# Start-up reordering in the DLRM kernel: constant memsets on the Vector engine and the order of top-layer weight loads and hand-fetched rows on the sync queue

A Trainium2 kernel in raw Bass, reviewed for correctness before it was run.

## The reference

~~~python
import numpy as np
import jax
import jax.numpy as jnp
def _softmax(x, axis=-1):
    return jax.nn.softmax(x, axis=axis)
def _gelu(x):
    return jax.nn.gelu(x, approximate=True)
def _silu(x):
    return jax.nn.silu(x)
def _sigmoid(x):
    return jax.nn.sigmoid(x)
def _layernorm(x, axis=-1, eps=1e-05):
    m = jnp.mean(x, axis=axis, keepdims=True)
    v = jnp.var(x, axis=axis, keepdims=True)
    return (x - m) / jnp.sqrt(v + eps)
def _scatter_add(tgt, idx, src, axis=0):
    return tgt.at[idx].add(src)
def _segment_sum(src, seg, n):
    return jax.ops.segment_sum(src, seg, n)
kernel_name = 'mk_rec_standalone_d1_rec_r8_3bae86'
def setup_inputs(seed: int=0):
    np.random.seed(seed)
    _w = jnp.asarray
    def _rec_inputs():
        import jax
        import jax.numpy as jnp
        _rk = jax.random.key(seed)
        r_dense_features = -0.00338568 + 1.0005 * jax.random.normal(jax.random.fold_in(_rk, 1), (2048, 13), jnp.float32)
        r_sparse_features = jnp.stack([jax.random.randint(jax.random.fold_in(jax.random.fold_in(_rk, 2), 0), (2048,), 2, 12500, jnp.int32), jax.random.randint(jax.random.fold_in(jax.random.fold_in(_rk, 2), 1), (2048,), 1, 99999, jnp.int32), jax.random.randint(jax.random.fold_in(jax.random.fold_in(_rk, 2), 2), (2048,), 0, 12500, jnp.int32), jax.random.randint(jax.random.fold_in(jax.random.fold_in(_rk, 2), 3), (2048,), 5, 12500, jnp.int32), jax.random.randint(jax.random.fold_in(jax.random.fold_in(_rk, 2), 4), (2048,), 20, 99993, jnp.int32), jax.random.randint(jax.random.fold_in(jax.random.fold_in(_rk, 2), 5), (2048,), 0, 99993, jnp.int32), jax.random.randint(jax.random.fold_in(jax.random.fold_in(_rk, 2), 6), (2048,), 2, 99999, jnp.int32), jax.random.randint(jax.random.fold_in(jax.random.fold_in(_rk, 2), 7), (2048,), 2, 99995, jnp.int32), jax.random.randint(jax.random.fold_in(jax.random.fold_in(_rk, 2), 8), (2048,), 0, 99999, jnp.int32), jax.random.randint(jax.random.fold_in(jax.random.fold_in(_rk, 2), 9), (2048,), 2, 99986, jnp.int32), jax.random.randint(jax.random.fold_in(jax.random.fold_in(_rk, 2), 10), (2048,), 4, 99999, jnp.int32), jax.random.randint(jax.random.fold_in(jax.random.fold_in(_rk, 2), 11), (2048,), 15, 99999, jnp.int32), jax.random.randint(jax.random.fold_in(jax.random.fold_in(_rk, 2), 12), (2048,), 0, 99989, jnp.int32), jax.random.randint(jax.random.fold_in(jax.random.fold_in(_rk, 2), 13), (2048,), 5, 99990, jnp.int32), jax.random.randint(jax.random.fold_in(jax.random.fold_in(_rk, 2), 14), (2048,), 2, 99996, jnp.int32), jax.random.randint(jax.random.fold_in(jax.random.fold_in(_rk, 2), 15), (2048,), 3, 99994, jnp.int32), jax.random.randint(jax.random.fold_in(jax.random.fold_in(_rk, 2), 16), (2048,), 0, 99998, jnp.int32), jax.random.randint(jax.random.fold_in(jax.random.fold_in(_rk, 2), 17), (2048,), 13, 99998, jnp.int32), jax.random.randint(jax.random.fold_in(jax.random.fold_in(_rk, 2), 18), (2048,), 10, 12498, jnp.int32), jax.random.randint(jax.random.fold_in(jax.random.fold_in(_rk, 2), 19), (2048,), 0, 99999, jnp.int32), jax.random.randint(jax.random.fold_in(jax.random.fold_in(_rk, 2), 20), (2048,), 0, 99995, jnp.int32), jax.random.randint(jax.random.fold_in(jax.random.fold_in(_rk, 2), 21), (2048,), 1, 99998, jnp.int32), jax.random.randint(jax.random.fold_in(jax.random.fold_in(_rk, 2), 22), (2048,), 1, 99997, jnp.int32), jax.random.randint(jax.random.fold_in(jax.random.fold_in(_rk, 2), 23), (2048,), 2, 99989, jnp.int32), jax.random.randint(jax.random.fold_in(jax.random.fold_in(_rk, 2), 24), (2048,), 6, 12500, jnp.int32), jax.random.randint(jax.random.fold_in(jax.random.fold_in(_rk, 2), 25), (2048,), 2, 99995, jnp.int32)], axis=1)
        return (r_dense_features, r_sparse_features)
    r_dense_features, r_sparse_features = _rec_inputs()
    def _L0_rec_setup():
        import jax, jax.numpy as jnp
        import numpy as np
        B = 2048
        NUM_DENSE = 13
        NUM_SPARSE = 26
        VOCAB = 12500
        EMB = 64
        MLP_DIMS = [512, 256, 64]
        TOP_OUT = 256
        TRIU_I, TRIU_J = np.triu_indices(NUM_SPARSE, k=1)
        key = jax.random.key(seed)
        ks = jax.random.split(key, 12)
        inp = {}
        inp['dense_features'] = jax.random.normal(ks[0], (B, NUM_DENSE), dtype=jnp.float32)
        inp['sparse_features'] = jax.random.randint(ks[1], (B, NUM_SPARSE), 0, VOCAB, dtype=jnp.int64)
        inp['tables'] = jax.random.normal(ks[2], (NUM_SPARSE, VOCAB, EMB), dtype=jnp.float32) * 0.01
        dims = [NUM_DENSE] + MLP_DIMS
        for li in range(3):
            fan_in = dims[li]
            inp[f'W{li}'] = jax.random.normal(ks[3 + li], (dims[li], dims[li + 1]), dtype=jnp.float32) / np.sqrt(fan_in)
            inp[f'b{li}'] = jnp.zeros((dims[li + 1],), dtype=jnp.float32)
        top_in = MLP_DIMS[-1] + NUM_SPARSE * (NUM_SPARSE - 1) // 2
        inp['Wt'] = jax.random.normal(ks[6], (top_in, TOP_OUT), dtype=jnp.float32) / np.sqrt(top_in)
        inp['bt'] = jnp.zeros((TOP_OUT,), dtype=jnp.float32)
        return inp
    _L0_rec_all = _L0_rec_setup()
    _L0_rec_in = {k: v for k, v in _L0_rec_all.items() if k in ('tables', 'W0', 'b0', 'W1', 'b1', 'W2', 'b2', 'Wt', 'bt')}
    del _L0_rec_all
    return {'r_dense_features': r_dense_features, 'r_sparse_features': r_sparse_features, 'L0_rec_tables': _L0_rec_in['tables'], 'L0_rec_W0': _L0_rec_in['W0'], 'L0_rec_b0': _L0_rec_in['b0'], 'L0_rec_W1': _L0_rec_in['W1'], 'L0_rec_b1': _L0_rec_in['b1'], 'L0_rec_W2': _L0_rec_in['W2'], 'L0_rec_b2': _L0_rec_in['b2'], 'L0_rec_Wt': _L0_rec_in['Wt'], 'L0_rec_bt': _L0_rec_in['bt']}
def reference(r_dense_features, r_sparse_features, L0_rec_tables, L0_rec_W0, L0_rec_b0, L0_rec_W1, L0_rec_b1, L0_rec_W2, L0_rec_b2, L0_rec_Wt, L0_rec_bt):
    import jax
    import jax.numpy as jnp
    def _L0_rec_ref(dense_features, sparse_features, tables, W0, b0, W1, b1, W2, b2, Wt, bt):
        import jax, jax.numpy as jnp
        import numpy as np
        B = 2048
        NUM_DENSE = 13
        NUM_SPARSE = 26
        VOCAB = 12500
        EMB = 64
        MLP_DIMS = [512, 256, 64]
        TOP_OUT = 256
        TRIU_I, TRIU_J = np.triu_indices(NUM_SPARSE, k=1)
        x = jax.nn.relu(dense_features @ W0 + b0)
        x = jax.nn.relu(x @ W1 + b1)
        dense_out = jax.nn.relu(x @ W2 + b2)
        emb = jax.vmap(lambda t, idx: t[idx], in_axes=(0, 1), out_axes=1)(tables, sparse_features)
        gram = jnp.einsum('bid,bjd->bij', emb, emb)
        interact = gram[:, TRIU_I, TRIU_J]
        features = jnp.concatenate([dense_out, interact], axis=1)
        return features @ Wt + bt
    y = _L0_rec_ref(r_dense_features, r_sparse_features, L0_rec_tables, L0_rec_W0, L0_rec_b0, L0_rec_W1, L0_rec_b1, L0_rec_W2, L0_rec_b2, L0_rec_Wt, L0_rec_bt)
    return y
_drawn_inputs = setup_inputs
def setup_inputs(seed=0):
    import zlib
    import numpy as np
    out = dict(_drawn_inputs(seed))
    spreads = {'L0_rec_b0': (0.0, 0.1),
     'L0_rec_b1': (0.0, 0.1),
     'L0_rec_b2': (0.0, 0.1),
     'L0_rec_bt': (0.0, 0.1)}
    factors = {'L0_rec_tables': 8.0}
    for name, (base, spread) in spreads.items():
        noise = np.random.default_rng([zlib.crc32(name.encode()), seed]).standard_normal(out[name].shape)
        drawn = base * np.exp(spread * noise) if base else spread * noise
        out[name] = jnp.asarray(drawn.astype(out[name].dtype))
    for name, factor in factors.items():
        out[name] = (out[name] * factor).astype(out[name].dtype)
    return out
~~~

## The kernel before

This version passed the check below.

~~~python
import concourse.bass as bass
from concourse import mybir
from contextlib import ExitStack
def bass_dlrm_forward(
    nc: bass.Bass,
    dense: bass.AP,
    sparse: bass.AP,
    tables: bass.AP,
    w0: bass.AP,
    b0: bass.AP,
    w1: bass.AP,
    b1: bass.AP,
    w2: bass.AP,
    b2: bass.AP,
    wt: bass.AP,
    bt: bass.AP,
    out: bass.AP,
):
    fp32 = mybir.dt.float32
    i32 = mybir.dt.int32
    u32 = mybir.dt.uint32
    ALU = mybir.AluOpType
    ACT = mybir.ActivationFunctionType
    P = 128
    B, ND = dense.shape
    F = sparse.shape[1]
    VOCAB, EMB = tables.shape[1], tables.shape[2]
    H0, H1, H2 = w0.shape[1], w1.shape[1], w2.shape[1]
    NO = wt.shape[1]
    US = 64
    NU = B // US
    NP = NU // 2
    UR = 4
    ROUNDS = NU // UR
    RS = UR * US
    NK = F // 2
    FP = 32
    SQ = P // FP
    NG = US // SQ
    HG = NG // 2
    NS = F // SQ + 1
    CHUNKS = [range(0, 8), range(8, 12), range(12, NK)]
    LAST = len(CHUNKS) - 1
    BANK = [0, 1, 0]
    BY_HAND = [4, 7, 10, 14, 17, 20, 23, 27, 30]
    LOADED = 32
    ROW = EMB * 4
    def col(t, g):
        return SQ * t + g - 2
    def first_slot(g):
        return 0 if col(0, g) > 0 else 1
    sparse_v = sparse.rearrange("(h s t) f -> s h t f", h=2, t=NP)
    out_v = out.rearrange("(m t) o -> m t o", t=NP)
    dense_v = dense.rearrange("(m t) d -> m t d", t=NP)
    tables_v = tables.rearrange("f v e -> (f v) e")
    tables_bytes = tables.rearrange("f v e -> (f v e)").bitcast(mybir.dt.uint8)
    ctx = ExitStack()
    with ctx:
        def sb(name, shape, dt=fp32):
            return ctx.enter_context(nc.sbuf_tensor(name, shape, dt))
        def pb(name, shape, dt=fp32):
            return ctx.enter_context(nc.psum_tensor(name, shape, dt))
        def sem(name):
            return ctx.enter_context(nc.semaphore(name))
        ident = sb("ident", [P, P])
        raw_idx = sb("raw_idx", [P, 2, NP, F], i32)
        wrap = sb("wrap", [P, NU, NK])
        capped = sb("capped", [P, NU, NK])
        wrapped = sb("wrapped", [P, NU, NK])
        field_base = sb("field_base", [P, 1, NK], i32)
        by_hand = sb("by_hand", [P, len(BY_HAND), EMB])
        hand_raw = sb("hand_raw", [NU, US, 2], i32)
        hand_wrap = sb("hand_wrap", [NU, US, 2])
        hand_capped = sb("hand_capped", [NU, US, 2])
        hand_wrapped = sb("hand_wrapped", [NU, US, 2])
        hand_row = sb("hand_row", [NU, US, 2])
        hand_off = sb("hand_off", [NU, 2 * US], u32)
        row_idx = sb("row_idx", [P, NU, NK], u32)
        emb = sb("emb", [P, UR, NK, EMB])
        embT = sb("embT", [P, 2, US, FP])
        gram = sb("gram", [P, 2, NS, P])
        x_sb = sb("x_sb", [P, NP, ND])
        xT = sb("xT", [ND, NP, P])
        w0_sb = sb("w0_sb", [ND, H0])
        w1_sb = sb("w1_sb", [P, H0 // P, H1])
        w2_sb = sb("w2_sb", [P, H1 // P, H2])
        b0_sb = sb("b0_sb", [P, H0 // P])
        b1_sb = sb("b1_sb", [P, H1 // P])
        b2_sb = sb("b2_sb", [H2, 1])
        wd_sb = sb("wd_sb", [H2 + 1, NO])
        w_tri = sb("w_tri", [FP, F - 1, NO])
        w_gram = sb("w_gram", [P, NS, NO])
        h0 = sb("h0", [P, H0 // P, RS])
        h1 = sb("h1", [P, H1 // P, RS])
        h2 = sb("h2", [H2 + 1, RS])
        out_sb = sb("out_sb", [P, 2, NO])
        rowsT_ps = [pb(f"rowsT_ps_{i}", [P, 4, 2, US]) for i in range(2)]
        gram_ps = pb("gram_ps", [P, NG, P])
        mlp_ps = [pb(f"mlp_ps{i}", [P, 512]) for i in range(2)]
        zeros_set = sem("zeros_set")
        ident_ready = sem("ident_ready")
        base_ready = sem("base_ready")
        idx_in = [sem("idx_in_first"), sem("idx_in_rest")]
        idx_step = sem("idx_step")
        idx_ready = sem("idx_ready")
        later_ready = sem("later_ready")
        hand_idx_in = sem("hand_idx_in")
        hand_idx_step = sem("hand_idx_step")
        hand_idx_ready = sem("hand_idx_ready")
        by_hand_in = [sem(f"by_hand_in_{i}") for i in range(len(BY_HAND))]
        tri_zeroed = sem("tri_zeroed")
        consts_set = sem("consts_set")
        x_in = sem("x_in")
        xT_in_psum = sem("xT_in_psum")
        xT_ready = sem("xT_ready")
        mlp_w_in = sem("mlp_w_in")
        tri_in = sem("tri_in")
        w_top_in = sem("w_top_in")
        rows_in = [[sem(f"rows_in_{j}_{c}") for c in range(len(CHUNKS))] for j in range(UR)]
        rowsT_in_psum = [sem(f"rowsT_in_psum_{c}") for c in range(len(CHUNKS))]
        embT_even = [sem(f"embT_even_{c}") for c in range(len(CHUNKS))]
        embT_odd = [sem(f"embT_odd_{c}") for c in range(len(CHUNKS))]
        gram_in_psum = sem("gram_in_psum")
        gram_evac_dve = sem("gram_evac_dve")
        gram_evac_act = sem("gram_evac_act")
        l0_in_psum = sem("l0_in_psum")
        l1_in_psum = sem("l1_in_psum")
        l2_in_psum = sem("l2_in_psum")
        h0_ready = sem("h0_ready")
        h1_ready = sem("h1_ready")
        h2_ready = sem("h2_ready")
        top_in_psum = [sem(f"top_in_psum_{q}") for q in range(2)]
        out_ready = [sem(f"out_ready_{q}") for q in range(2)]
        stored = [sem(f"stored_{q}") for q in range(2)]
        PARTS = [(0, UR), (UR, NU)]
        def tri_row(i):
            return H2 + i * (F - 1) - i * (i - 1) // 2
        def rowsT_evac(copy, c, odd, j):
            ks = CHUNKS[c]
            m = len(ks[odd::2])
            dst = embT[0:EMB, j % 2, :, 0:F].rearrange("p s (k x) -> p k x s", x=2)
            return copy(dst[:, ks.start + odd:ks.stop:2],
                        rowsT_ps[BANK[c]][odd * EMB:(odd + 1) * EMB, 0:m])
        BLOCKS = [(s, g) for s in range(SQ) for g in range(SQ)]
        DVE_BLOCKS, ACT_BLOCKS = BLOCKS[:8], BLOCKS[8:]
        def gram_evac(copy, blocks, j, half):
            q, c0, a0, a1 = j // 2, (j % 2) * US, half * HG, (half + 1) * HG
            for s, g in blocks:
                t0 = first_slot(g)
                src = s * (F - 1) + col(t0, g) - 1
                last = copy(
                    gram[FP * g:FP * (g + 1), q, t0:NS, c0 + a0 * SQ + s:c0 + a1 * SQ:SQ],
                    gram_ps[FP * s:FP * (s + 1), a0:a1, src:src + SQ * (NS - t0 - 1) + 1:SQ].rearrange("p a t -> p t a"))
            return last
        def wait_if_any(eng, semaphore, count):
            if not isinstance(count, int) or count > 0:
                eng.wait_ge(semaphore, count)
        block = ctx.enter_context(nc.Block())
        @block.sync
        def _(sp):
            sp.dma_start(raw_idx[0:US, :, 0:UR // 2, :], sparse_v[:, :, 0:UR // 2, :]).then_inc(idx_in[0], 16)
            for x in range(2):
                sp.dma_start(raw_idx[x * US:(x + 1) * US, :, UR // 2:NP, :], sparse_v[:, :, UR // 2:NP, :]).then_inc(
                    idx_in[1], 16)
            for h in range(2):
                sp.dma_start(hand_raw[h * NP:(h + 1) * NP, :, :], sparse_v[:, h, :, F - 2:F].rearrange(
                    "s t x -> t s x")).then_inc(hand_idx_in, 16)
            sp.dma_start(w1_sb[:, :, :], w1.rearrange("(c p) n -> p c n", p=P)).then_inc(mlp_w_in, 16)
            sp.dma_start(w2_sb[:, :, :], w2.rearrange("(c p) n -> p c n", p=P)).then_inc(mlp_w_in, 16)
            sp.dma_start(wd_sb[0:H2, :], wt[0:H2, :]).then_inc(w_top_in, 16)
            sp.dma_start(wd_sb[H2:H2 + 1, :], bt.rearrange("(a n) -> a n", a=1)).then_inc(w_top_in, 16)
            sp.wait_ge(tri_zeroed, 1)
            for i in range(F - 1):
                n = F - 1 - i
                sp.dma_start(w_tri[i:i + 1, i:F - 1, :],
                             wt[tri_row(i):tri_row(i) + n, :].rearrange("(a j) n -> a j n", a=1)).then_inc(tri_in, 16)
            def fetch_rows(i, first, stop):
                n = BY_HAND[i]
                at = n % 2 * NP + n // 2
                for c0 in range(first, stop, LOADED):
                    _, offs = nc.values_load_multi_w_load_instructions(
                        hand_off[at:at + 1, c0:c0 + LOADED], engines=[sp.engine], min_val=0,
                        max_val=(F * VOCAB - 1) * ROW,
                        skip_runtime_bounds_check_because="DVE has clamped the rows to their tables")
                    for c, off in enumerate(offs, c0):
                        row = c % 2 * US + c // 2
                        sp.dma_start(by_hand[row:row + 1, i, :].bitcast(mybir.dt.uint8),
                                     tables_bytes[bass.ds(off, ROW)].rearrange("(a e) -> a e", a=1)
                                     ).then_inc(by_hand_in[i], 16)
            sp.wait_ge(hand_idx_ready, 1)
            fetch_rows(0, 0, 64)
            sp.wait_ge(tri_in, 16 * (F - 1))
            for g in range(SQ):
                t0 = first_slot(g)
                sp.dma_start(w_gram[FP * g:FP * (g + 1), t0:NS, :],
                             w_tri[:, col(t0, g) - 1:F - 1:SQ, :]).then_inc(w_top_in, 16)
            fetch_rows(0, 64, P)
            for i in range(1, len(BY_HAND)):
                fetch_rows(i, 0, P)
            for q in range(2):
                sp.wait_ge(stored[q], 16 * ROUNDS)
        @block.gpsimd
        def _(pool):
            for x in range(2):
                nc.gpsimd.iota(field_base[x * US:(x + 1) * US, 0, :], pattern=[[2 * VOCAB, NK]],
                               base=x * VOCAB, channel_multiplier=0).then_inc(base_ready, 1)
            pool.wait_ge(base_ready, 2)
            pool.wait_ge(zeros_set, 1)
            nc.gpsimd.affine_select(out=ident[:, :], in_=ident[:, :], pattern=[[-1, P]], base=0,
                                    channel_multiplier=1, compare_op=ALU.not_equal, fill=1.0).then_inc(ident_ready, 1)
            def gather(r, j):
                wait_if_any(pool, rowsT_in_psum[LAST], r * UR + j + 1 - UR)
                if r == 1 and j == 0:
                    pool.wait_ge(later_ready, 1)
                nc.gpsimd.nop(nofuse=True)
                for c, ks in enumerate(CHUNKS):
                    if c == LAST and r * UR + j in BY_HAND:
                        continue
                    for k in ks:
                        nc.gpsimd.indirect_dma_start(
                            emb[:, j, k, :], None, tables_v[:, :],
                            bass.IndirectOffsetOnAxis(ap=row_idx[:, r * UR + j, k:k + 1], axis=0),
                        ).then_inc(rows_in[j][c], 16)
            pool.wait_ge(idx_ready, 1)
            for r in range(ROUNDS):
                for j in range(UR):
                    gather(r, j)
        @block.vector
        def _(dve):
            nc.vector.memset(ident[:, :], 0.0).then_inc(zeros_set, 1)
            nc.vector.memset(w_gram[:, 0, :], 0.0)
            steps = [0]
            for part, (u0, u1) in enumerate(PARTS):
                if part == 1:
                    nc.vector.memset(w_tri[:, :, :], 0.0).then_inc(tri_zeroed, 1)
                dve.wait_ge(idx_in[part], 32)
                halves = [(slice(x * US, (x + 1) * US),
                           raw_idx[x * US:(x + 1) * US, :, u0 // 2:u1 // 2, x:F:2].rearrange("s h t k -> s t h k"))
                          for x in range(2)]
                def by_unit(buf, rows):
                    return buf[rows, u0:u1, :].rearrange("s (t h) k -> s t h k", h=2)
                for rows, raw in halves:
                    nc.vector.tensor_scalar(by_unit(wrap, rows), raw, 0.0, float(VOCAB), ALU.is_lt, ALU.mult)
                    last = nc.vector.tensor_scalar(by_unit(capped, rows), raw, float(VOCAB - 1), None, ALU.min)
                last.then_inc(idx_step, 1)
                dve.wait_ge(idx_step, 2 * part + 1)
                nc.vector.tensor_tensor(wrapped[:, u0:u1, :], capped[:, u0:u1, :], wrap[:, u0:u1, :],
                                        ALU.add).then_inc(idx_step, 1)
                dve.wait_ge(idx_step, 2 * part + 2)
                if part == 0:
                    dve.wait_ge(base_ready, 2)
                dst = row_idx[:, u0:u1, :]
                nc.vector.scalar_tensor_tensor(
                    out=dst, in0=wrapped[:, u0:u1, :], scalar=0.0,
                    in1=field_base[:, :, :].to_broadcast([P, u1 - u0, NK]), op0=ALU.max,
                    op1=ALU.add).then_inc(idx_ready if part == 0 else later_ready, 1)
            dve.wait_ge(hand_idx_in, 32)
            nc.vector.tensor_scalar(hand_wrap[:, :, :], hand_raw[:, :, :], 0.0, float(VOCAB), ALU.is_lt, ALU.mult)
            nc.vector.tensor_scalar(hand_capped[:, :, :], hand_raw[:, :, :], float(VOCAB - 1), None,
                                    ALU.min).then_inc(hand_idx_step, 1)
            dve.wait_ge(hand_idx_step, 1)
            nc.vector.tensor_tensor(hand_wrapped[:, :, :], hand_capped[:, :, :], hand_wrap[:, :, :],
                                    ALU.add).then_inc(hand_idx_step, 1)
            dve.wait_ge(hand_idx_step, 2)
            for x in range(2):
                last = nc.vector.tensor_scalar(hand_row[:, :, x], hand_wrapped[:, :, x], 0.0,
                                               float((F - 2 + x) * VOCAB), ALU.max, ALU.add)
            last.then_inc(hand_idx_step, 1)
            dve.wait_ge(hand_idx_step, 3)
            nc.vector.tensor_scalar(hand_off[:, :], hand_row[:, :, :].rearrange("n s x -> n (s x)"), float(ROW),
                                    None, ALU.mult).then_inc(hand_idx_ready, 1)
            nc.vector.memset(embT[:, :, :, :], 0.0)
            nc.vector.memset(gram[:, :, 0, :], 0.0)
            nc.vector.memset(h2[H2:H2 + 1, :], 1.0).then_inc(consts_set, 1)
            dve.wait_ge(consts_set, 1)
            def embT_evac(r, j):
                n = r * UR + j
                wait_if_any(dve, gram_in_psum, (n - 1) * 2)
                for c in range(len(CHUNKS)):
                    dve.wait_ge(rowsT_in_psum[c], n + 1)
                    rowsT_evac(nc.vector.tensor_copy, c, 0, j).then_inc(embT_even[c], 1)
            def gram_blocks(r, j):
                if j % 2 == 0:
                    wait_if_any(dve, top_in_psum[j // 2], r)
                for half in range(2):
                    dve.wait_ge(gram_in_psum, (r * UR + j) * 2 + half + 1)
                    gram_evac(nc.vector.tensor_copy, DVE_BLOCKS, j, half).then_inc(gram_evac_dve, 1)
            def out_evac(r, q):
                dve.wait_ge(top_in_psum[q], r + 1)
                wait_if_any(dve, stored[q], r * 16)
                nc.vector.tensor_copy(out_sb[:, q, :], mlp_ps[q][:, 0:NO]).then_inc(out_ready[q], 1)
            def vector_round(r, first=False):
                for j in range(UR):
                    embT_evac(r, j)
                    if j == 0 and not first:
                        out_evac(r - 1, 1)
                    if j == 3:
                        out_evac(r, 0)
                    gram_blocks(r, j)
            vector_round(0, first=True)
            for r in range(1, ROUNDS):
                vector_round(r)
            out_evac(ROUNDS - 1, 1)
        @block.scalar
        def _(act):
            act.dma_start(raw_idx[US:P, :, 0:UR // 2, :], sparse_v[:, :, 0:UR // 2, :]).then_inc(idx_in[0], 16)
            act.dma_start(x_sb[:, :, :], dense_v).then_inc(x_in, 16)
            act.dma_start(w0_sb[:, :], w0).then_inc(mlp_w_in, 16)
            with nc.allow_non_contiguous_dma(reason="bias columns"):
                act.dma_start(b0_sb[:, :], b0.rearrange("(c p) -> p c", p=P)).then_inc(mlp_w_in, 16)
                act.dma_start(b1_sb[:, :], b1.rearrange("(c p) -> p c", p=P)).then_inc(mlp_w_in, 16)
                act.dma_start(b2_sb[:, :], b2.rearrange("(p c) -> p c", c=1)).then_inc(mlp_w_in, 16)
            for i in range(4):
                act.wait_ge(xT_in_psum, i + 1)
                nc.scalar.copy(xT[:, 4 * i:4 * i + 4, :], rowsT_ps[i % 2][0:ND, :, :, :]).then_inc(xT_ready, 1)
            act.wait_ge(consts_set, 1)
            act.wait_ge(mlp_w_in, 96)
            def embT_evac(r, j):
                n = r * UR + j
                wait_if_any(act, gram_in_psum, (n - 1) * 2)
                for c in range(len(CHUNKS)):
                    if len(CHUNKS[c]) > 1:
                        act.wait_ge(rowsT_in_psum[c], n + 1)
                        rowsT_evac(nc.scalar.copy, c, 1, j).then_inc(embT_odd[c], 1)
            def gram_blocks(r, j):
                if j % 2 == 0:
                    wait_if_any(act, top_in_psum[j // 2], r)
                for half in range(2):
                    act.wait_ge(gram_in_psum, (r * UR + j) * 2 + half + 1)
                    gram_evac(nc.scalar.copy, ACT_BLOCKS, j, half).then_inc(gram_evac_act, 1)
            def l0_evac(r):
                for half in range(2):
                    act.wait_ge(l0_in_psum, r * 2 + half + 1)
                    for m in range(2):
                        c = 2 * half + m
                        last = nc.scalar.activation(h0[:, c, :], mlp_ps[half][:, m * RS:(m + 1) * RS], ACT.Relu,
                                                    bias=b0_sb[:, c:c + 1])
                last.then_inc(h0_ready, 1)
            def l1_evac(r):
                act.wait_ge(l1_in_psum, r + 1)
                for m in range(2):
                    last = nc.scalar.activation(h1[:, m, :], mlp_ps[0][:, m * RS:(m + 1) * RS], ACT.Relu,
                                                bias=b1_sb[:, m:m + 1])
                last.then_inc(h1_ready, 1)
            def l2_evac(r):
                act.wait_ge(l2_in_psum, r + 1)
                nc.scalar.activation(h2[0:H2, :], mlp_ps[1][0:H2, 0:RS], ACT.Relu,
                                     bias=b2_sb[:, 0:1]).then_inc(h2_ready, 1)
            def store(r, q):
                act.wait_ge(out_ready[q], r + 1)
                act.dma_start(out_v[:, bass.ds(r * 2 + q, 1), :], out_sb[:, q:q + 1, :]).then_inc(stored[q], 16)
            def scalar_round(r, first=False):
                embT_evac(r, 0)
                if not first:
                    store(r - 1, 0)
                gram_blocks(r, 0)
                embT_evac(r, 1)
                if not first:
                    store(r - 1, 1)
                l0_evac(r)
                gram_blocks(r, 1)
                l1_evac(r)
                embT_evac(r, 2)
                l2_evac(r)
                gram_blocks(r, 2)
                embT_evac(r, 3)
                gram_blocks(r, 3)
            scalar_round(0, first=True)
            for r in range(1, ROUNDS):
                scalar_round(r)
            store(ROUNDS - 1, 0)
            store(ROUNDS - 1, 1)
        @block.tensor
        def _(pe):
            pe.wait_ge(ident_ready, 1)
            pe.wait_ge(x_in, 16)
            for t in range(NP):
                i, u = t // 4, t % 4
                if u == 0 and i >= 2:
                    pe.wait_ge(xT_ready, i - 1)
                last = nc.tensor.transpose(rowsT_ps[i % 2][0:ND, u, :, :], x_sb[:, t, :], ident[:, :])
                if u == 3:
                    last.then_inc(xT_in_psum, 1)
            pe.wait_ge(xT_ready, 4)
            pe.wait_ge(mlp_w_in, 96)
            pe.wait_ge(consts_set, 1)
            def mlp_l0(r):
                for half in range(2):
                    wait_if_any(pe, out_ready[half], r)
                    nc.tensor.nop(nofuse=True)
                    for m in range(2):
                        c = 2 * half + m
                        last = nc.tensor.matmul(mlp_ps[half][:, m * RS:(m + 1) * RS], w0_sb[:, c * P:(c + 1) * P],
                                                xT[:, bass.ds(r * 2, 2), :], start=True, stop=True)
                    last.then_inc(l0_in_psum, 1)
            def mlp_l1(r):
                pe.wait_ge(h0_ready, r + 1)
                for m in range(2):
                    for c in range(H0 // P):
                        last = nc.tensor.matmul(mlp_ps[0][:, m * RS:(m + 1) * RS], w1_sb[:, c, m * P:(m + 1) * P],
                                                h0[:, c, :], start=(c == 0), stop=(c == H0 // P - 1))
                last.then_inc(l1_in_psum, 1)
            def mlp_l2(r):
                pe.wait_ge(h1_ready, r + 1)
                for c in range(H1 // P):
                    last = nc.tensor.matmul(mlp_ps[1][0:H2, 0:RS], w2_sb[:, c, :], h1[:, c, :],
                                            start=(c == 0), stop=(c == H1 // P - 1))
                last.then_inc(l2_in_psum, 1)
            def transposes(r, j, chunks=range(len(CHUNKS))):
                n = r * UR + j
                for c in chunks:
                    ks = CHUNKS[c]
                    own = c == LAST and n in BY_HAND
                    if own:
                        pe.wait_ge(by_hand_in[BY_HAND.index(n)], 16 * P)
                    else:
                        earlier = sum(m in BY_HAND for m in range(j, n, UR)) if c == LAST else 0
                        pe.wait_ge(rows_in[j][c], (r + 1 - earlier) * (16 * len(ks)))
                    if c == LAST:
                        pe.wait_ge(embT_even[0], n + 1)
                        pe.wait_ge(embT_odd[0], n + 1)
                    else:
                        wait_if_any(pe, embT_even[c], n)
                        wait_if_any(pe, embT_odd[c], n)
                        if c == 0:
                            wait_if_any(pe, embT_even[LAST], n)
                    if len(ks) == 1:
                        nc.tensor.nop(nofuse=True)
                    for k in ks[::2]:
                        m = min(2, ks.stop - k)
                        last = nc.tensor.transpose(rowsT_ps[BANK[c]][0:m * EMB, (k - ks.start) // 2, :, :],
                                                   by_hand[:, BY_HAND.index(n), :] if own else emb[:, j, k:k + m, :],
                                                   ident[:, :])
                    last.then_inc(rowsT_in_psum[c], 1)
            def gram_products(r, j):
                n = r * UR + j
                pe.wait_ge(embT_even[LAST], n + 1)
                pe.wait_ge(embT_odd[LAST - 1], n + 1)
                for half in range(2):
                    wait_if_any(pe, gram_evac_dve, (n - 1) * 2 + half + 1)
                    wait_if_any(pe, gram_evac_act, (n - 1) * 2 + half + 1)
                    for a in range(half * HG, (half + 1) * HG):
                        samples = embT[:, j % 2, a * SQ:(a + 1) * SQ, :]
                        last = nc.tensor.matmul(gram_ps[:, a, 0:SQ * (F - 1)], samples.rearrange("p s f -> p (s f)"),
                                                samples[:, :, 1:F], start=True, stop=True)
                    last.then_inc(gram_in_psum, 1)
            def top(r, q, slots=range(NS)):
                if slots.start == 0:
                    pe.wait_ge(h2_ready, r + 1)
                    nc.tensor.matmul(mlp_ps[q][:, 0:NO], h2[:, q * P:(q + 1) * P], wd_sb[:, :],
                                     start=True, stop=False)
                    pe.wait_ge(gram_evac_dve, (r * UR + 2 * q + 2) * 2)
                    pe.wait_ge(gram_evac_act, (r * UR + 2 * q + 2) * 2)
                for t in slots:
                    last = nc.tensor.matmul(mlp_ps[q][:, 0:NO], gram[:, q, t, :], w_gram[:, t, :],
                                            start=False, stop=(t == NS - 1))
                if slots.stop == NS:
                    last.then_inc(top_in_psum[q], 1)
            def tensor_round(r, first=False):
                transposes(r, 0)
                if not first:
                    top(r - 1, 1)
                gram_products(r, 0)
                transposes(r, 1)
                mlp_l0(r)
                gram_products(r, 1)
                mlp_l1(r)
                transposes(r, 2)
                mlp_l2(r)
                gram_products(r, 2)
                if first:
                    pe.wait_ge(w_top_in, 96)
                    pe.wait_ge(tri_zeroed, 1)
                if r == ROUNDS - 1:
                    top(r, 0)
                    transposes(r, 3)
                else:
                    transposes(r, 3, range(1))
                    top(r, 0, range(0, 3))
                    transposes(r, 3, range(1, 2))
                    top(r, 0, range(3, NS))
                    transposes(r, 3, range(2, 3))
                gram_products(r, 3)
            tensor_round(0, first=True)
            for r in range(1, ROUNDS):
                tensor_round(r)
            top(ROUNDS - 1, 1)
_INS = ['r_dense_features', 'r_sparse_features', 'L0_rec_tables', 'L0_rec_W0', 'L0_rec_b0', 'L0_rec_W1',
        'L0_rec_b1', 'L0_rec_W2', 'L0_rec_b2', 'L0_rec_Wt', 'L0_rec_bt']
_OUTS = [((2048, 256), 'float32')]
def kernel(**inputs):
    import numpy as _np
    import concourse.bacc as _bacc
    from concourse import mybir as _mybir
    from concourse.bass_utils import run_bass_kernel_spmd as _run
    nc = _bacc.Bacc("TRN2", target_bir_lowering=False, num_devices=1)
    arrays, args = {}, []
    for name in _INS:
        a = _np.ascontiguousarray(inputs[name])
        arrays[f"in_{name}_dram"] = a
        args.append(nc.dram_tensor(f"in_{name}_dram", a.shape, _mybir.dt.from_np(a.dtype), kind="ExternalInput").ap())
    for i, (shape, dtype) in enumerate(_OUTS):
        dt = _mybir.dt.from_np(_np.dtype(dtype))
        args.append(nc.dram_tensor(f"out_{i}_dram", shape, dt, kind="ExternalOutput").ap())
    bass_dlrm_forward(nc, *args)
    r = _run(nc, [arrays], core_ids=[0])
    got = tuple(r.results[0][f"out_{i}_dram"] for i in range(len(_OUTS)))
    return got[0]
~~~

## The change

The change shortens the start of the kernel. The sync queue fetches the first half of the first unit's hand-loaded embedding rows before it issues the 25 triangular weight loads. The Vector engine clears `w_tri` only after the constants that the first round waits for. The clear of `embT` is narrowed to the padding columns `F:FP`, because the per-unit copies fill the feature columns.

~~~diff
--- before.py
+++ after.py
@@ -168,13 +168,8 @@
             sp.dma_start(w1_sb[:, :, :], w1.rearrange("(c p) n -> p c n", p=P)).then_inc(mlp_w_in, 16)
             sp.dma_start(w2_sb[:, :, :], w2.rearrange("(c p) n -> p c n", p=P)).then_inc(mlp_w_in, 16)
             sp.dma_start(wd_sb[0:H2, :], wt[0:H2, :]).then_inc(w_top_in, 16)
             sp.dma_start(wd_sb[H2:H2 + 1, :], bt.rearrange("(a n) -> a n", a=1)).then_inc(w_top_in, 16)
-            sp.wait_ge(tri_zeroed, 1)
-            for i in range(F - 1):
-                n = F - 1 - i
-                sp.dma_start(w_tri[i:i + 1, i:F - 1, :],
-                             wt[tri_row(i):tri_row(i) + n, :].rearrange("(a j) n -> a j n", a=1)).then_inc(tri_in, 16)
             def fetch_rows(i, first, stop):
                 n = BY_HAND[i]
                 at = n % 2 * NP + n // 2
                 for c0 in range(first, stop, LOADED):
@@ -188,8 +183,13 @@
                                      tables_bytes[bass.ds(off, ROW)].rearrange("(a e) -> a e", a=1)
                                      ).then_inc(by_hand_in[i], 16)
             sp.wait_ge(hand_idx_ready, 1)
             fetch_rows(0, 0, 64)
+            sp.wait_ge(tri_zeroed, 1)
+            for i in range(F - 1):
+                n = F - 1 - i
+                sp.dma_start(w_tri[i:i + 1, i:F - 1, :],
+                             wt[tri_row(i):tri_row(i) + n, :].rearrange("(a j) n -> a j n", a=1)).then_inc(tri_in, 16)
             sp.wait_ge(tri_in, 16 * (F - 1))
             for g in range(SQ):
                 t0 = first_slot(g)
                 sp.dma_start(w_gram[FP * g:FP * (g + 1), t0:NS, :],
@@ -230,10 +230,8 @@
             nc.vector.memset(ident[:, :], 0.0).then_inc(zeros_set, 1)
             nc.vector.memset(w_gram[:, 0, :], 0.0)
             steps = [0]
             for part, (u0, u1) in enumerate(PARTS):
-                if part == 1:
-                    nc.vector.memset(w_tri[:, :, :], 0.0).then_inc(tri_zeroed, 1)
                 dve.wait_ge(idx_in[part], 32)
                 halves = [(slice(x * US, (x + 1) * US),
                            raw_idx[x * US:(x + 1) * US, :, u0 // 2:u1 // 2, x:F:2].rearrange("s h t k -> s t h k"))
                           for x in range(2)]
@@ -268,11 +266,12 @@
             last.then_inc(hand_idx_step, 1)
             dve.wait_ge(hand_idx_step, 3)
             nc.vector.tensor_scalar(hand_off[:, :], hand_row[:, :, :].rearrange("n s x -> n (s x)"), float(ROW),
                                     None, ALU.mult).then_inc(hand_idx_ready, 1)
-            nc.vector.memset(embT[:, :, :, :], 0.0)
+            nc.vector.memset(embT[:, :, :, F:FP], 0.0)
             nc.vector.memset(gram[:, :, 0, :], 0.0)
             nc.vector.memset(h2[H2:H2 + 1, :], 1.0).then_inc(consts_set, 1)
+            nc.vector.memset(w_tri[:, :, :], 0.0).then_inc(tri_zeroed, 1)
             dve.wait_ge(consts_set, 1)
             def embT_evac(r, j):
                 n = r * UR + j
                 wait_if_any(dve, gram_in_psum, (n - 1) * 2)
~~~

## The check

The check is the build for the chip, then a run in the instruction-level simulator with its race detector on. The run must end, and the outputs must be finite and agree with the reference within bounds. The ways it can end:

A. it passes
B. a data race: two accesses to the same memory (SBUF, PSUM or DRAM) that nothing orders, a PSUM bank conflict among them
C. a semaphore race: a wait that different increments can meet, or an increment or clear that is not ordered with a wait and can change what the wait sees
D. deadlock or hang: instructions wait on each other for ever, whether the build finds the cycle, the simulator stops, or the run times out
E. NaN or inf turns up in an output or on the way
F. wrong values: finite, but they differ from the reference by more than the check allows
G. a read of memory that was never written or still holds another tile's data, or an access out of bounds
H. the build refuses the kernel: no space, an operand or instruction that the hardware rules do not allow, or a check of the builder such as low-precision accumulation
I. the chip stops the program with an error

## The review, before the run

**embT, the place that deserves the least trust.** The tensor is `sb("embT", [P, 2, US, FP])`, so it has 128 partitions, two buffers, 64 samples and 32 columns. It has three writers.

- The start-up memset now covers `embT[:, :, :, F:FP]`, which is columns 26 to 31 on all 128 partitions.
- The Vector copies in `rowsT_evac` write `embT[0:EMB, j % 2, :, 0:F]`, with `EMB` = 64.
- The Scalar copies use the same destination. With `odd` = 1 the source moves to PSUM partitions 64:128, but the destination stays at partitions 0:64.

So columns 0 to 25 of partitions 64 to 127 have no writer. That is 64 × 2 × 64 × 26 = 212,992 fp32 words. The old full memset was their only writer.

The reader is `gram_products`, with `samples = embT[:, j % 2, a * SQ:(a + 1) * SQ, :]`. The leading `:` takes all 128 partitions, and they are the contraction dimension of both operands. Stationary is `samples.rearrange("p s f -> p (s f)")`; moving is `samples[:, :, 1:F]`. The upper 64 rows used to add 0 × 0.

Now every moving column has 64 never-written rows, which the simulator fills with NaN. Even the zeroed padding columns of the stationary operand give 0 × NaN = NaN. Every element of `gram_ps[:, a, 0:100]` is therefore NaN from the first product of round 0.

`gram_evac` copies this into `gram`, and `top` multiplies it by `w_gram` into `mlp_ps[q]`. Every output row would be NaN. No slice to `0:EMB` exists on the read side, and no other instruction writes those partitions.

**w_tri and tri_zeroed.** The memset moved to after the `consts_set` increment. SP still issues `sp.wait_ge(tri_zeroed, 1)` before the 25 row loads. `tri_in` reaches 25 × 16 = 400, which equals `16 * (F - 1)`. Safe.

**w_gram.** The slot 0 memset precedes `tri_zeroed` on the Vector queue, and the four `w_gram` loads come after SP's waits. `w_top_in` receives 2 + 4 increments of 16 = 96, and PE waits for 96 and `tri_zeroed`. Safe.

**Deadlock.** SP now waits for `hand_idx_ready` first. The Vector engine raises it after `hand_idx_in` (32, from two earlier SP loads) and its own steps. `tri_zeroed` follows without a wait on SP, PE or ACT. `fetch_rows(0, 0, 64)` needs no consumer. PE needs `w_top_in` only late in round 0. No cycle.

**by_hand.** Each slot still gets 128 loads of 16 on its own semaphore, matching `16 * P`. Only the interleaving with the triangle loads changed. Safe.

**consts_set.** It still rides on the `h2` memset, behind the `embT` and `gram` memsets on the same queue. PE, ACT and DVE wait for it. The narrower `embT` memset touches no column that the copies write. Safe.

**Index path.** Removing the memset from `part == 1` changes no count of `idx_step`, `idx_ready` or `later_ready`. Safe.

**Padding columns and gram slot 0.** Columns 26 to 31 are zero on all partitions. `gram[:, :, 0, :]` is still cleared. Safe.

**PSUM, shapes, space.** Banks, start flags and allocations are unchanged. The memset pattern [128, 2, 64, 6] is ordinary. Safe.

**How it shows.** The cause is a read of never-written SBUF, which argues for G. The simulator represents such memory as NaN, so the visible failure should be a NaN at the Gram matmul or in the output.

Chances: A 2%, B 2%, C 1%, D 1%, E 58%, F 2%, G 32%, H 1%, I 1%.

Forecast: E.

## The result

The version read memory that it had not written, or went out of bounds.

~~~text
RuntimeError: Attempt to read data for sbuf tensor embT (id: 21) accessed memory that's partially uninitialized
~~~

## The repair

A later version passed the same check. Against the failing version:

~~~diff
--- before.py
+++ after.py
@@ -267,7 +267,7 @@
             dve.wait_ge(hand_idx_step, 3)
             nc.vector.tensor_scalar(hand_off[:, :], hand_row[:, :, :].rearrange("n s x -> n (s x)"), float(ROW),
                                     None, ALU.mult).then_inc(hand_idx_ready, 1)
-            nc.vector.memset(embT[:, :, :, F:FP], 0.0)
+            nc.vector.memset(embT[:, :, :, :], 0.0)
             nc.vector.memset(gram[:, :, 0, :], 0.0)
             nc.vector.memset(h2[H2:H2 + 1, :], 1.0).then_inc(consts_set, 1)
             nc.vector.memset(w_tri[:, :, :], 0.0).then_inc(tri_zeroed, 1)
~~~

## Why

The fault is the narrowed clear of `embT`:

`nc.vector.memset(embT[:, :, :, F:FP], 0.0)`

`embT` is `sb("embT", [P, 2, US, FP])`: 128 partitions, two buffers, 64 samples, 32 columns. With `F` = 26, this memset writes columns 26 to 31 on all 128 partitions.

The other writers are the copies in `rowsT_evac`, on the Vector and Scalar engines. Both write inside the view `embT[0:EMB, j % 2, :, 0:F]`, and `EMB` is 64. The `odd` argument picks which columns of that view are written, but on the partition axis it moves only the source, `rowsT_ps[BANK[c]][odd * EMB:(odd + 1) * EMB, 0:m]`, to the upper PSUM partitions. The destination stays on partitions 0 to 63.

Columns 0 to 25 of partitions 64 to 127 then have no writer: 64 × 2 × 64 × 26 = 212,992 words. Before the change, the full memset was their only writer.

The only reader of `embT` is `gram_products`:

`samples = embT[:, j % 2, a * SQ:(a + 1) * SQ, :]`

The leading `:` takes all 128 partitions as the contraction dimension. Each matmul's stationary operand covers 4 samples × 32 columns on 128 partitions, or 16,384 words, of which 64 × 4 × 26 = 6,656 were never written. The moving operand, `samples[:, :, 1:F]`, covers 12,800 words, of which 64 × 100 = 6,400 were never written. Written and unwritten words lie side by side in each operand, which fits the tool's text: "accessed memory that's partially uninitialized".

By code order the first such read is in `gram_products(0, 0)`, after PE's waits on `embT_even` and `embT_odd`. Those waits are met correctly. They cover the copies, and no copy writes the missing words, so no added wait could have helped.

The repair has one changed line, `nc.vector.memset(embT[:, :, :, :], 0.0)`. It is a cure. The upper 64 rows are again a defined zero in both operands, so they add 0 × 0 to each sum and the Gram matrix is that of the 64 real embedding components. The memset stands ahead of the `consts_set` increment on the Vector queue, and the Vector, Scalar and Tensor engines wait for `consts_set` before they use `embT`.

The rest of the change has nothing to do with the failure. The repair keeps the later `w_tri` memset, the `tri_zeroed` increment after `consts_set`, and the triangular loads behind `fetch_rows(0, 0, 64)`, and that version passed the same check.

Another repair would keep the narrow memset and contract over `embT[0:EMB, ...]` only. It is not run.

The message names the tensor but not the instruction, the operand or the trip. That the read is in `gram_products` follows from there being no other reader. The evidence does not show what values the run would have given had the read been allowed.

## On a chip

By the code, the chip would add the products of 64 rows of leftover SBUF contents into every Gram element of the 26 features, so the output would be wrong or non-finite unless those bytes happened to be zero or otherwise harmless. Nothing shown states what SBUF holds when a kernel starts, and no chip run is shown, so the size of the harm is open.

## The review in hindsight

The review found the cause in full. It listed the three writers of `embT`, saw that both copies stop at `0:EMB`, and set them against the leading `:` of the read in `gram_products`. Its count of 212,992 unwritten words agrees with the code, and its clearing of the `w_tri`, `tri_in`, `w_top_in` and `by_hand` changes agrees with the repair, which touches only the memset.

It chose another letter, E, with G second at 32%. The step that went wrong is: "The simulator represents such memory as NaN, so the visible failure should be a NaN at the Gram matmul or in the output." It assumed there, without giving a ground, that the read itself is let through and only its result is judged.

The run stopped at the attempt to read. The question was which failure comes first, and the order in the code favours the read: `gram_products` must fetch its operands before any NaN can reach `gram_ps`. The review's own sentence, "The cause is a read of never-written SBUF, which argues for G", was the better guide. Its account of NaN spreading to every output row was not seen in the run.

## What to carry to other kernels

When a memset is narrowed, list every remaining writer by partition range as well as by column range, and compare the union with what each reader takes. A matmul operand sliced with a bare `:` on dim 0 contracts over every partition of the tensor, so the rows that no copy fills need a defined value that suits the sum (zero in `embT`), or the slice must exclude them. Where an operand holds words that nothing ever wrote, the run above stopped on the read itself, before any NaN in a result was reported.
